# A change to a kernel

A Trainium2 kernel in raw Bass. Each change is traced through the code before it is run; then its result is given, and at the end why.

## The inputs

From the reference program:

~~~python
kernel_name = 'mk_flamingo_gated_d2_seqx_r2_d05e49'
~~~

The reference program's inputs, by name, type and shape:

~~~text
x: float32 [2, 2048, 512]
ctx_1024: float32 [2, 77, 512]
mask_BxS2_bf0: bool [2, 77]
g_xattn: float32 [2]
g_ffn: float32 [2]
L0_xattn_W: float32 [512, 512]
L0_xattn_b: float32 [512]
L0_ffn_w_up: float32 [2048, 512]
L0_ffn_w_down: float32 [512, 2048]
L1_xattn_Wq: float32 [512, 512]
L1_xattn_bq: float32 [512]
L1_xattn_Wkv: float32 [512, 1024]
L1_xattn_bkv: float32 [1024]
L1_xattn_Wout: float32 [512, 512]
L1_xattn_bout: float32 [512]
L1_ffn_gate_w: float32 [2048, 512]
L1_ffn_up_w: float32 [2048, 512]
L1_ffn_down_w: float32 [512, 2048]
L1_ffn_s_in: float32 [1]
L1_ffn_s_in_down: float32 [1]
~~~

## The kernel

This version passes the check below. Parts that the changes do not touch are left out, as marked.

~~~python
import numpy as np
import concourse.bass as bass
from concourse import mybir
from contextlib import ExitStack
F32, F16, BF16, F8 = mybir.dt.float32, mybir.dt.float16, mybir.dt.bfloat16, mybir.dt.float8e4
U8, U16, U32 = mybir.dt.uint8, mybir.dt.uint16, mybir.dt.uint32
ALU = mybir.AluOpType
ACT = mybir.ActivationFunctionType
AX = mybir.AxisListType
P = 128
B, S, D = 2, 2048, 512
M = 77
F = 2048
KD = D // P
KF = F // P
TILES = 4
T = TILES * P
GROUPS = B * S // T
HEADS, HD = 16, 32
HC = P // HD
NC = HEADS // HC
BLOCK = 16
PIECES = F * D // (P * F)
# ... lines 24 to 27 left out
FP4_PIECES = [(n, i) for n in range(3) for i in range(PIECES)]
QUANT_PARTS = 5
START1 = (0, 1, 6, 7)
STATS1_AT = {2: (2,), 3: (3,)}
# ... lines 32 to 37 stand in the diff
UP_AT = {T2_AT + 1 + i: i for i in range(UPS_A)}
VAR4_AT = TILES * NC + 1
# ... lines 40 to 65 left out
TAIL_PARTS = ((0, 1), (2,), (3,), (4,))
PREP_SLOTS = SLOT_STATS1
# ... lines 68 to 99 stand in the diff
            return sb(name, [P, n], F32)
        gate_in, tg = cols("gate_in", 4), cols("tg", 4)
# ... lines 102 to 108 left out
        x_sc, x_g, h_sc, h_g, half_cg, kap, kd, cg, kap_s, hs_sc, hs_g = (each[:, i:i + 1] for i in range(11))
        xin = sb("xin", [P, TILES, D], F32)
        xb = sb("xb", [P, TILES, D], F32)
        x3 = sb("x3", [P, TILES, D], F32)
        xt = [sb(f"xt{i}", [P, KD, T], F16) for i in range(2)]
        region = sb("region", [P, 2 * KF * T], F16)
# ... lines 115 to 121 left out
        def f32_at(at, n):
            return region[:, at:at + 2 * n].bitcast(F32)
# ... lines 124 to 134 stand in the diff
        assert at <= 2 * half - 2 * D
        g32 = sb("g32", [P, 2, T], F32)
        sq, acc = sb("sq", [P, T], F32), sb("acc", [P, T], F32)
        on3 = acc[:, :]
# ... lines 139 to 144 left out
        rn, nm1, rs1, rr1 = (cols(n, TILES) for n in ("rn", "nm1", "rs1", "rr1"))
        ms, rms, rr2 = (cols(n, TILES) for n in ("ms", "rms", "rr2"))
# ... lines 147 to 153 stand in the diff
        spare = pair[:, :, :].rearrange("p r f -> p (r f)").bitcast(F32)
        xqt = sb("xqt", [P, TILES, KD, P], BF16)
        hqt = sb("hqt", [P, KF, P], BF16)
        th = sb("th", [P, 2, D], F32)
        NB = F // BLOCK
        amax, sc, ex, sr = (cols(n, NB) for n in ("amax", "sc", "ex", "sr"))
# ... lines 160 to 192 stand in the diff
        sm = {n: ctx.enter_context(nc.semaphore("p_" + n)) for n in names}
        sg = {n: ctx.enter_context(nc.semaphore("g_" + n)) for n in per}
        def tile_at(n, lag):
            t, c = divmod(n - lag, NC)
            return t if c == NC - 1 and 0 <= t < TILES else None
# ... lines 198 to 210 stand in the diff
        @block.sync
# ... lines 212 to 219 stand in the diff
                name = f"loaded_piece{m % 2}"
                w = (gate_w, up_w, down_w)[n]
                if n < 2:
                    load(dst.rearrange("p (c d) -> p c d", c=TILES),
                         w.rearrange("(c p) d -> p c d", p=P)[:, TILES * i:TILES * (i + 1), :], name)
                else:
# ... lines 226 to 231 stand in the diff
                load(dst[:, :], src, "loaded_small")
            sp.sem_inc(sg["stored"], ahead["stored"])
            load(wkv_s, chunks(wkv, KD), "loaded_kv")
# ... lines 235 to 241 stand in the diff
                load(stage_dn[i].rearrange("p (k d) -> p k d", k=KF // 2),
# ... lines 243 to 250 stand in the diff
                    sp.wait_ge(sm["ctx_done"], 2)
                else:
                    sp.wait_ge(sm["wmax_part"], m - 1)
                load_piece(piece_in[m % 2], n, i, m)
# ... lines 255 to 267 stand in the diff
                    want(sp, made, g, CHUNKS * (t + 1))
                    if t >= 2 and i == 0:
                        want(sp, "dn", g, t - 1)
                    sp.dma_start_transpose(ht[i][:, t % 2], hn[i][:, t % 2]).then_inc(sg[done], 16)
            for m, (n, i) in enumerate(FP4_PIECES):
                if m < 2:
                    sp.wait_ge(sm["wmax_part"], len(FP4_PIECES) - 1 + m)
                else:
                    sp.wait_ge(sm["piece_read"], m - 1)
# ... lines 277 to 279 left out
                if m in HT_AFTER:
                    turn_ht(0, HT_AFTER[m])
# ... lines 282 to 289 stand in the diff
                    want(sp, "xqt", g, 16)
                sp.dma_start_transpose(xqt[:, 2 * h:2 * h + 2].rearrange("p t k c -> p (t k) c"),
                                       hq[:, 2 * h * D:2 * (h + 1) * D]).then_inc(sg["xqt"], 16)
            def turn_h(g, t):
# ... lines 294 to 296 left out
                sp.dma_start_transpose(hqt[:, :, :], hq[:, :]).then_inc(sg["hqt"], 16)
            def turn_last(g, a):
                want(sp, "hq", g, TILES + a)
                want(sp, "gu", g)
                sp.dma_start_transpose(last_t[:, a * KF // 2:(a + 1) * KF // 2, :],
                                       hq[:, 2 * a * D:2 * (a + 1) * D]).then_inc(sm[f"last_turn{a}"], 16)
            def store(g, b):
                want(sp, "out4", g, 2 * b + 2)
                sp.dma_start(out_g_ap[g, b], x3[:, 2 * b:2 * b + 2, :]).then_inc(sg["stored"], 16)
            def turns(g, g1, g2):
# ... lines 307 to 312 left out
                if g1 is not None:
# ... lines 314 to 327 stand in the diff
                    for a in range(2):
# ... lines 329 to 334 left out
        def _(pool):
            eng = nc.gpsimd
            eng.memset(ident[:, :], 0.0).then_inc(sm["pool_step"], 1)
            eng.memset(powers[:, 0, :], -0.5).then_inc(sm["pool_step"], 1)
            eng.memset(powers[:, 1, :], 0.5).then_inc(sm["pool_step"], 1)
            pool.wait_ge(sm["pool_step"], 3)
# ... lines 341 to 343 left out
            eng.tensor_tensor(w_o[1][:, :, :], spare_w, w_o[0][:, :, :], ALU.subtract).then_inc(sm["wout_lo"], 1)
            pool.wait_ge(sm["tern_part"], 2)
            eng.tensor_tensor(wsum[:, 1:2], wsum[:, 1:2], wsum[:, 2:3], ALU.add).then_inc(sm["pool_step"], 1)
            pool.wait_ge(sm["pool_step"], 4)
# ... lines 348 to 351 left out
            def root(stage, g):
                want(pool, f"var{stage}", g)
                eng.tensor_tensor(rstd[:, 0, :], ve[:, 0, :], powers[:, 0, :], ALU.pow).then_inc(sg[f"rstd{stage}"], 1)
            def root1(g, a):
# ... lines 356 to 370 stand in the diff
                for s in range(UP_SLOTS):
                    t, n = divmod(s, CHUNKS)
                    ns = slice(n * D, (n + 1) * D)
# ... lines 374 to 376 left out
                    eng.tensor_tensor(hn[1][:, t % 2, ns], g32[:, s % 2, :], hn[0][:, t % 2, ns],
                                      ALU.subtract).then_inc(sg["hl"], 1)
# ... lines 379 to 400 left out
        def _(act):
# ... lines 402 to 432 left out
            def up(g, s):
# ... lines 434 to 440 left out
                eng.activation(hn[0][:, t % 2, n * D:(n + 1) * D], bank[s % 2][:, :], ACT.Gelu).then_inc(sg["hh"], 1)
                want(act, "g32", g, s + 1)
                eng.activation(sq[:, :], g32[:, s % 2, :], ACT.Square,
                               accum_out=ssq[:, t, n:n + 1]).then_inc(sg["sq"], 1)
            def tanh4(g, u):
# ... lines 446 to 457 stand in the diff
                    want(act, "ql", g, c - 1)
                eng.activation(q32[:, c % 2, :], bank[2 + c % 2][:, :], ACT.Identity,
                               bias=bq[:, c:c + 1]).then_inc(sg["q32"], 1)
                eng.activation(qt[0][:, c, :], bank[2 + c % 2][:, :], ACT.Identity,
                               bias=bq[:, c:c + 1]).then_inc(sg["qh"], 1)
# ... lines 463 to 474 stand in the diff
                    m = n - 2
# ... lines 476 to 483 stand in the diff
                if t is not None:
                    want(act, "ott", g, t + 1)
                    if t:
                        want(act, "out3", g, t)
                    eng.activation(ot[0], bank[3][:, :].rearrange("p (k t) -> p k t", k=KD),
                                   ACT.Copy).then_inc(sg["oth"], 1)
# ... lines 490 to 519 left out
        def _(dve):
            eng = nc.vector
            steps = [0]
            def done(ins):
                steps[0] += 1
                ins.then_inc(sm["dve_step"], 1)
            def settle():
                dve.wait_ge(sm["dve_step"], steps[0])
            def split(hi, lo, src):
# ... lines 529 to 543 stand in the diff
                                       b0[:, c:c + 1], None, ALU.add))
            settle()
            eng.memset(th[0:1, 0, 0:1], 0.0).then_inc(sm["ctx_done"], 1)
# ... lines 547 to 554 left out
            done(eng.tensor_copy(crow[0:1], hi2[0:1]))
            dve.wait_ge(sm["loaded_q"], 16)
# ... lines 557 to 563 stand in the diff
                settle()
                split(vals0[0][:, b, :], vals0[1][:, b, :], sq[0:M, :])
                settle()
# ... lines 567 to 575 stand in the diff
            for c in range(NC):
                done(eng.tensor_scalar(kt, bank[c // 2][:, 256 * (c % 2):256 * (c % 2) + B * M], bk[:, c:c + 1], HD ** -0.5,
                                       ALU.add, ALU.mult))
                settle()
                for i in range(2):
                    for j in range(HC):
                        rows = slice(HD * j, HD * (j + 1))
# ... lines 583 to 585 left out
                        else:
                            done(eng.tensor_tensor(keys1[1][rows, :, c, j, :], src, keys1[0][rows, :, c, j, :], ALU.subtract))
                    settle()
# ... lines 589 to 595 stand in the diff
                dve.wait_ge(sm[name], 16 * len(stages))
# ... lines 597 to 623 left out
            def norm(stage, g, src, tiles=range(TILES)):
                want(dve, f"rstd{stage}", g, 1 + tiles[0] // 2 if stage == 1 else None)
                scale = rstd[:, 0, :]
                if stage == 2:
# ... lines 628 to 636 left out
                    scale = rn[:, :]
                for t in tiles:
                    eng.tensor_scalar(xn[:, t, :], src[:, t, :], mv[:, 0, t, 0:1], scale[:, t:t + 1],
                                      ALU.subtract, ALU.mult).then_inc(sg[f"xn{stage}"], 1)
            def x_lo(stage, g, t):
                want(dve, f"xh{stage}", g, t + 1)
                sl = slice(t * P, (t + 1) * P)
# ... lines 644 to 656 stand in the diff
                        norm_stats(1, g, (2, 3))
# ... lines 658 to 665 left out
                if (u := tile1_at(n, 4)) is not None:
                    want(dve, "p1h", g, u + 1)
                    eng.tensor_tensor(pt1[1][:, u % 2, :], bank[u % 2][0:M, P:2 * P], pt1[0][:, u % 2, :],
                                      ALU.subtract).then_inc(sg["p1l"], 1)
# ... lines 670 to 728 left out
            def quantise(src, scale, gain, parts, last, piece=None, tiles=range(TILES)):
                nt = len(tiles)
                bs, fs = (slice(tiles[0] * n, (tiles[0] + nt) * n) for n in (NB // 4, D))
                peaks, sc_, ex_, sr_ = (a[:, bs] for a in (amax, sc, ex, sr))
# ... lines 733 to 739 stand in the diff
                if 0 in parts:
                    done(eng.tensor_reduce(peaks, blocks, AX.X, ALU.max, apply_absolute_value=True))
# ... lines 742 to 759 left out
                if 4 in parts:
# ... lines 761 to 763 left out
                    eng.tensor_tensor(hq_pairs, pairs, wide, ALU.mult).then_inc(last, 1)
# ... lines 765 to 772 left out
                quantise(src, x_sc[:, :], x_g[:, :], parts, sg["xq"], tiles=(2 * a, 2 * a + 1))
# ... lines 774 to 789 stand in the diff
                    if t:
                        want(dve, "hqt", g, 16 * t)
# ... lines 792 to 794 left out
            def out4(g, t, b=7):
                want(dve, "dn4", g, t + 1)
                eng.scalar_tensor_tensor(x3[:, t, :], bank[b][:, :], kd[:, :], x3[:, t, :], ALU.mult,
                                         ALU.add).then_inc(sg["out4"], 1)
            def prepare(m, q):
                n, i = FP4_PIECES[m]
                if q == PREPS[0][1]:
                    if i == 0:
                        block_scales(kept_w[n], th[:, 0, :], th[:, 1, :], kept_w[n], scale_w[n],
# ... lines 804 to 811 stand in the diff
                eng.tensor_reduce(nm3[:, n % 2, :], bank[4 + n % 2][:, 0:HC * M].rearrange("p (h m) -> p h m", h=HC),
                                  AX.X, ALU.max, negate=True).then_inc(sg["nm3"], 1)
            def attend(g, n):
                t = tile_at(n, 5)
                if t is not None:
# ... lines 817 to 838 stand in the diff
                    eng.tensor_tensor(ot[1], bank[3][:, :].rearrange("p (k t) -> p k t", k=KD), ot[0],
                                      ALU.subtract).then_inc(sg["otl"], 1)
                t = tile_at(n, 9)
                if t is not None:
# ... lines 843 to 845 left out
                    eng.scalar_tensor_tensor(x3[:, t, :], bank[3][:, :], tg[:, 1:2], xb[:, t, :],
                                             ALU.mult, ALU.add).then_inc(sg["x3"], 1)
# ... lines 848 to 935 left out
                eng.tensor_reduce(wmax[:, n:n + 1], kept_w[n], AX.X, ALU.max).then_inc(sm["wmax_all"], 1)
# ... lines 937 to 959 left out
            scalar(h_g[:, :], kap[:, :], SHRINK, ALU.mult)
# ... lines 961 to 968 stand in the diff
            g = GROUPS - 1
# ... lines 970 to 1002 left out
        def _(pe):
            mm, tr = nc.tensor.matmul, nc.tensor.transpose
            def product(out, pairs):
                for n, (lhs, rhs) in enumerate(pairs):
                    last = mm(out, lhs, rhs, start=(n == 0), stop=(n == len(pairs) - 1))
                return last
            pe.wait_ge(sm["loaded_w0t"], 2 * 16)
            for c in range(KD):
                cs = slice(c * P, (c + 1) * P)
                last = product(bank[6 + c // 2][:, 256 * (c % 2):256 * (c % 2) + B * M],
                               [(w0t_s[:, k, cs], ct[:, k, :]) for k in range(KD)])
            last.then_inc(sm["ctx_psum"], 1)
            pe.wait_ge(sm["loaded_w0"], 16)
            pe.wait_ge(sm["ctx_done"], 1)
            for c in range(KD):
                product(bank[2 + c // 2][:, 256 * (c % 2):256 * (c % 2) + B * M],
# ... lines 1019 to 1028 stand in the diff
            last.then_inc(sm["ctx_psum"], 1)
            pe.wait_ge(sm["tern_done"], 3)
# ... lines 1031 to 1038 stand in the diff
                    want(pe, "x1", g, t + 3)
                elif stage == 3:
                    want(pe, "hh", g)
                for k in range(KD):
                    last = tr(state_bank(stage, t)[:, k * P:(k + 1) * P], xn[:, t, k * P:(k + 1) * P], ident[:, :])
                last.then_inc(sg[f"tr{stage}"], 1)
            def stage1(g, n):
                if (u := tile1_at(n, 2)) is not None:
                    b = u // 2
                    want(pe, "xl1", g, u + 1)
                    sl = slice(u * P, (u + 1) * P)
# ... lines 1050 to 1088 left out
            def down(g, t, q, first, halves=(0, 1)):
# ... lines 1090 to 1095 left out
                for f in [4 * q + 2 * h + j for h in halves for j in range(2)]:
                    for i in range(2):
                        last = mm(bank[2 + t % 2][:, :], ht[i][:, t % 2, f, :], w_dn[:, f, :],
                                  start=(f == 0 and i == 0), stop=(f == KF - 1 and i == 1))
                if q == 3 and 1 in halves:
# ... lines 1101 to 1124 stand in the diff
                if q == 0:
                    want(pe, "qh", g + 1)
                    want(pe, "hqt", g)
                for k in range(4 * q, 4 * q + 4):
                    last = mm(bank[3][:, :], hqt[:, k, :], w_down[:, k, :], start=(k == 0), stop=(k == KF - 1))
                if q == 3:
                    last.then_inc(sg["dn4"], 1)
# ... lines 1132 to 1141 left out
            def scores(g, n):
# ... lines 1143 to 1148 left out
                if n >= 2:
                    want(pe, "p3", g, n - 1)
# ... lines 1151 to 1158 stand in the diff
                if 4 <= n <= TILES * NC + 3:
# ... lines 1160 to 1184 stand in the diff
                    want(pe, "on3", g, t + 1)
# ... lines 1186 to 1189 left out
                    for k in range(KD):
                        last = tr(bank[3][:, k * P:(k + 1) * P], on3[:, k * P:(k + 1) * P], ident[:, :])
                    last.then_inc(sg["ott"], 1)
# ... lines 1193 to 1228 left out
                    if s4 is not None and s in DOWN4_LAST:
                        down4(s4, DOWN4_LAST[s])
# ... lines 1231 to 1238 stand in the diff
            g = GROUPS - 1
            phase_a(g, None)
# ... lines 1241 to 1246 left out
            for k in range(KF):
                if k % (KF // 2) == 0:
                    pe.wait_ge(sm[f"last_turn{2 * k // KF}"], 16)
                last = mm(bank[7][:, :], last_t[:, k, :], w_down[:, k, :], start=(k == 0), stop=(k == KF - 1))
            last.then_inc(sg["dn4"], 1)
def kernel(x, ctx_1024, mask_BxS2_bf0, g_xattn, g_ffn, L0_xattn_W, L0_xattn_b, L0_ffn_w_up, L0_ffn_w_down,
# ... lines 1253 to 1256 left out
    def rows(a, n):
        return np.broadcast_to(a, (n,) + a.shape)
    def by_chunk(a):
        return a.reshape(KD, P).T
    ctx_1024 = np.asarray(ctx_1024)
# ... lines 1262 to 1268 stand in the diff
        w_up_t=np.asarray(L0_ffn_w_up).T, w_dn_t=np.asarray(L0_ffn_w_down).T,
        wq=L1_xattn_Wq, bq_c=by_chunk(np.asarray(L1_xattn_bq)),
        wkv=L1_xattn_Wkv, bk_c=by_chunk(bkv[:D]), bv_r=rows(bkv[D:], M),
# ... lines 1272 to 1282 left out
~~~

## The check

Each version is built for the chip and then run in the instruction-level simulator with its race detector on. The run must end, and the outputs must be finite and agree with the reference within bounds. A version can fail by a data race, a semaphore race, a deadlock, NaN or inf, wrong values, a read of memory that it has not written, or a refusal by the build. The simulator fills memory that was never written with NaN and refuses most reads of bytes that still belong to an earlier tile.

## Change 1, to the kernel above

~~~diff
--- before.py
+++ after.py
@@ -32,6 +32,7 @@
 NORM1_AT = 5
 LATE_QUANT, LATE_DOWN, LATE_OUT = 2, (4, 5, 6, 7), 8
 VAR2_AT = START1[-1] + 7
+STATS1_STEP = max(STATS1_AT)
 NORM2_AT = VAR2_AT + 2
 T2_AT = NORM2_AT + 1
 UPS_A = 8
@@ -68,32 +69,33 @@
 PREPS = [(m, q) for m in range(len(FP4_PIECES)) for q in range(2, QUANT_PARTS)]
 PREP_AT = {s: PREPS[len(PREPS) * s // PREP_SLOTS:len(PREPS) * (s + 1) // PREP_SLOTS] for s in range(PREP_SLOTS)}
 POOL_MS = {UPS_A + 5: 0, UP_SLOTS: 1}
-ROOT4_AFTER = UPS_A - 4
+ROOT4_AFTER = UPS_A - 2
 HT_AFTER = {3: 0, 4: 1, 6: 2, 8: 3}
+WT_AT = [16 * (TILES * min(m, 2 * PIECES) + max(m - 2 * PIECES, 0)) for m in range(len(FP4_PIECES) + 1)]
+WT_DONE = WT_AT[-1]
 RADD = bass.bass_isa.ReduceOp.add
 RMAX = bass.bass_isa.ReduceOp.max
-def build(nc, x, ctx_t, ctx_n, mask, gates, s_in_r, w0, w0_t, b0_c, w_up_t, w_dn_t, wq, bq_c, wkv, bk_c,
+def build(nc, x, ctx_t, ctx_n, mask, mask_t, gates, s_in_r, w0, w0_t, b0_c, w_up_t, w_dn_t, wq, bq_c, wkv, bk_c,
           bv_r, wout, bout_r, gate_w, up_w, down_w, out):
     with ExitStack() as ctx:
         def sb(name, shape, dt):
             return ctx.enter_context(nc.sbuf_tensor(name, shape, dt))
         w_up = sb("w_up", [P, KD, F], F8)
         w_dn = sb("w_dn", [P, KF, D], F8)
-        w_gate = sb("w_gate", [P, KF, D], BF16)
-        w_gup = sb("w_gup", [P, KF, D], BF16)
+        w_gate = sb("w_gate", [P, KD, F], BF16)
+        w_gup = sb("w_gup", [P, KD, F], BF16)
         w_down = sb("w_down", [P, KF, D], BF16)
         w_q = [sb(f"w_q{i}", [P, KD, D], F16) for i in range(2)]
         w_o = [sb(f"w_o{i}", [P, KD, D], F16) for i in range(2)]
         keys0 = [sb(f"keys0{i}", [P, KD, B, M], F16) for i in range(2)]
         vals0 = [sb(f"vals0{i}", [M, B, D], F16) for i in range(2)]
         keys1 = [sb(f"keys1{i}", [P, B, NC, HC, M], F16) for i in range(2)]
-        vals1 = [sb(f"vals1{i}", [M, B, D], F16) for i in range(2)]
+        vals1 = [sb(f"vals1{i}", [M, B, HEADS, HD + 1], F16) for i in range(2)]
         row_one = sb("row_one", [P, P], F16)
         crow = sb("crow", [P, B, M], F16)
-        row_one_b = sb("row_one_b", [P, P], BF16)
-        mrow = sb("mrow", [P, B, HC, M], BF16)
         borow = sb("borow", [P, D], F16)
         ident = sb("ident", [P, P], F32)
+        ident_h = sb("ident_h", [P, P], F16)
         ones = sb("ones", [P, 1], F32)
         powers = sb("powers", [P, 2, TILES], F32)
         def cols(name, n):
@@ -124,11 +126,12 @@
         qt = [region[:, i * KD * T:(i + 1) * KD * T].rearrange("p (c t) -> p c t", c=NC) for i in range(2)]
         q32 = f32_at(2 * KD * T, 2 * T).rearrange("p (r t) -> p r t", r=2)
         at = 2 * KD * T + 4 * T
-        pt3 = [region[:, at + i * 2 * HC * P:at + (i + 1) * 2 * HC * P].rearrange("p (r h t) -> p r h t", r=2, h=HC)
-               for i in range(2)]
+        pt3 = region[:, at:at + 4 * HC * P].rearrange("p (r i h t) -> p r i h t", r=2, i=2, h=HC)
         xn = f32_at(half, TILES * D).rearrange("p (t d) -> p t d", t=TILES)
         at = half + 2 * TILES * D
         p3 = f32_at(at, 2 * HC * M).rearrange("p (r h m) -> p r h m", r=2, h=HC)
+        at += 4 * HC * M
+        ph3 = region[:, at:at + 4 * HC * M].rearrange("p (r i h m) -> p r i h m", r=2, i=2, h=HC)
         at += 4 * HC * M
         ot = [region[:, 2 * half - (2 - i) * D:2 * half - (1 - i) * D].rearrange("p (k t) -> p k t", k=KD)
               for i in range(2)]
@@ -147,7 +150,8 @@
         ssq = sb("ssq", [P, TILES, CHUNKS], F32)
         ve2, sdev = sb("ve2", [P, 2, TILES], F32), sb("sdev", [P, 2, TILES], F32)
         nm3 = sb("nm3", [P, 2, HC], F32)
-        rs3, rr3 = sb("rs3", [P, 2, HEADS], F32), cols("rr3", HEADS)
+        rr3 = cols("rr3", HEADS)
+        keep_t, counts, ctm_mean = cols("keep_t", B), cols("counts", B), sb("ctm_mean", [P, KD, B], F32)
         hid = sb("hid", [P, F], F32)
         pair = sb("pair", [P, 2, F], F16)
         code_all, hq = pair[:, 0, :], pair[:, 1, :].bitcast(BF16)
@@ -160,33 +164,35 @@
         sc_b = sb("sc_b", [P, 2 * NB], BF16)
         flat_down, flat_hqt = (a[:, :, :].rearrange("p a d -> p (a d)") for a in (w_down, hqt))
         last_t = xqt[:, :, :, :].rearrange("p t k c -> p (t k) c")
-        xqt_all = xqt[:, :, :, :].rearrange("p t k c -> p (t k c)")
         xqt_rows = xqt[:, :, :, :].rearrange("p t k c -> p t (k c)")
         NW = PIECES * NB
         kept_w = [a[:, at:at + 2 * NW].bitcast(F32) for a, at in ((flat_down, 0), (flat_down, 2 * NW), (flat_hqt, 0))]
         scale_w = [a[:, at:at + 2 * NW] for a, at in ((flat_down, 4 * NW), (flat_down, 6 * NW), (flat_hqt, 2 * NW))]
         kept = [kept_w[n][:, i * NB:(i + 1) * NB] for n, i in FP4_PIECES]
         scale_b = [scale_w[n][:, 2 * i * NB:2 * (i + 1) * NB] for n, i in FP4_PIECES]
-        piece_codes = (hq[:, :], xqt_all)
         piece_in = (hid[:, :], x3[:, :, :].rearrange("p t d -> p (t d)"))
         ct = xb[:, 0:2, :].rearrange("p a d -> p (a d)")[:, 0:KD * B * M].rearrange("p (k n) -> p k n", k=KD)
         et = g32[:, :, :].rearrange("p a d -> p (a d)")[:, 0:KD * B * M].rearrange("p (k n) -> p k n", k=KD)
-        mask_b = xqt_rows[0:1, 2, :].bitcast(U8)[:, 0:B * M].rearrange("p (b m) -> p b m", b=B)
+        mask_b = xqt_rows[:, 2, :].bitcast(U8)[:, 0:B * M].rearrange("p (b m) -> p b m", b=B)
+        mask_c = xqt_rows[0:M, 2, :].bitcast(U8)[:, B * M:B * M + B]
+        keep = xqt_rows[:, 3, :].bitcast(F32)[:, 0:B * M].rearrange("p (b m) -> p b m", b=B)
+        ctm = hqt[:, :, :].rearrange("p a d -> p (a d)").bitcast(F32)[:, 0:KD * B * M].rearrange(
+            "p (k n) -> p k n", k=KD)
         w0_s = stage_w[:, 0:2048].rearrange("p (k d) -> p k d", k=KD)
         w0t_s = stage_w[:, 2048:4096].rearrange("p (k d) -> p k d", k=KD)
         wkv_s = stage_w[:, 4096:8192].rearrange("p (k d) -> p k d", k=KD)
         spare_w = spare.rearrange("p (k d) -> p k d", k=KD)
         hid_w = hid[:, :].rearrange("p (k d) -> p k d", k=KD)
         bank = [ctx.enter_context(nc.psum_tensor(f"bank{i}", [P, D], F32)) for i in range(8)]
-        names = ("pool_step pool_const dve_step loaded_small loaded_w0 loaded_w0t loaded_b0 loaded_kv loaded_q "
+        names = ("pool_step pool_split pool_const dve_step loaded_small loaded_mask mask_done loaded_w0 loaded_w0t loaded_b0 loaded_kv loaded_q "
                  "loaded_o loaded_up loaded_dn loaded_piece0 loaded_piece1 split wout_hi wout_lo ctx_psum ctx_done tern_part tern_done wsum_all "
-                 "wmax_part wmax_all piece_read piece_codes wt_even wt_odd last_turn0 last_turn1 tanh_done").split()
-        per = dict(xin0=16, xin1=16, var1=2, var2=1, var3=1, var4=2, rstd1=2, rstd2=1, rstd3=1, rstd4=2,
+                 "wmax_part wmax_all piece_read piece_codes wt_done last_turn0 last_turn1 tanh_done").split()
+        per = dict(xin=32, var1=2, var2=1, var3=1, var4=2, rstd1=2, rstd2=1, rstd3=1, rstd4=2,
                    xn1=4, xn2=4, xn3=4, tr1=4, tr2=4, tr3=4, xh1=4, xh2=4, xh3=4, xl1=4, xl2=4, xl3=4,
                    sc1=4, nm1=4, ex1=4, p1t=4, p1h=4, p1l=4, o1=4, x1=4,
                    up=16, g32=16, hh=16, hl=16, sq=16, ms=2, rms=2, ht_even=64, ht_odd=64, dn=4, x2=4,
                    qp=4, q32=4, qh=4, ql=4, sc3=16, nm3=16, p3=16, p3t=16, p3h=16,
-                   p3l=16, o3=16, on3=4, ott=4, oth=4, otl=4, out3=4, x3=4,
+                   ps3=16, o3=16, on3=4, ott=4, oth=4, otl=4, out3=4, x3=4,
                    xq=2, xqt=32, gu=16, th=16, gate=16, hg=16, hid=16, hq=4, hqt=64, dn4=4,
                    out4=4, stored=32)
         ahead = dict(stored=per["stored"])
@@ -198,13 +204,16 @@
         def tile1_at(n, lag):
             return START1.index(n - lag) if n - lag in START1 else None
         def state_bank(stage, t):
-            return bank[t % 2 + (4 if stage == 2 and t >= 2 else 0)]
+            return bank[(0, 1, 4, 6)[t] if stage == 2 else t % 2]
         def want_ht(eng, g, t):
             want(eng, ("ht_even", "ht_odd")[t % 2], g, 32 * (t // 2 + 1))
         def want(eng, name, g, k=None):
             eng.wait_ge(sg[name], g * per[name] + (per[name] if k is None else k) + ahead.get(name, 0))
-        def gu_bank(u, i):
-            return 4 + (2 * u + i) % 3
+        def o3_heads(c):
+            flat = bank[2][:, HC * (HD + 1) * c:HC * (HD + 1) * (c + 1)] if c < NC - 1 else bank[5][:, D - HC * (HD + 1):D]
+            return flat.rearrange("p (h e) -> p h e", h=HC)
+        def turned3(m):
+            return bank[6 + m % 2][0:M, :].bitcast(F16).rearrange("p (i h t) -> p i h t", i=2, h=HC)
         x_g_ap = x.rearrange("b (g t p) d -> g b p t d", t=TILES // B, p=P)
         out_g_ap = out.rearrange("b (g t p) d -> g b p t d", t=TILES // B, p=P)
         block = ctx.enter_context(nc.Block())
@@ -212,8 +221,9 @@
         def _(sp):
             def load(dst, src, name):
                 sp.dma_start(dst, src).then_inc(sm[name], 16)
-            def load_x(g, b):
-                sp.dma_start(xin[:, 2 * b:2 * b + 2, :], x_g_ap[g, b]).then_inc(sg[f"xin{b}"], 16)
+            def load_x(g):
+                for b in range(B):
+                    sp.dma_start(xin[:, 2 * b:2 * b + 2, :], x_g_ap[g, b]).then_inc(sg["xin"], 16)
             def chunks(w, k):
                 return w.rearrange("(k p) d -> p k d", k=k)
             def load_piece(dst, n, i, m):
@@ -226,6 +236,8 @@
                     load(dst, w[i * P:(i + 1) * P, :], name)
             load(ct.rearrange("p k (b m) -> p k b m", b=B), ctx_t.rearrange("(k p) b m -> p k b m", p=P), "loaded_w0t")
             load(w0t_s, chunks(w0_t, KD), "loaded_w0t")
+            load(mask_b, mask, "loaded_mask")
+            load(mask_c, mask_t, "loaded_mask")
             load(b0[:, :], b0_c, "loaded_b0")
             load(w0_s, chunks(w0, KD), "loaded_w0")
             for dst, src in ((gate_in, gates), (s_in, s_in_r), (bq, bq_c), (bk, bk_c)):
@@ -235,7 +247,6 @@
             load(x3[0:M, 0:2, :], ctx_n, "loaded_kv")
             load(x3[0:M, 2, :], bv_r, "loaded_kv")
             load(x3[0:2, 3, :], bout_r, "loaded_kv")
-            load(mask_b, mask, "loaded_kv")
             load(hid_w, chunks(wq, KD), "loaded_q")
             load(spare.rearrange("p (k d) -> p k d", k=KD), chunks(wout, KD), "loaded_o")
             for i in range(2):
@@ -243,8 +254,7 @@
                      chunks(w_dn_t, KF)[:, i * KF // 2:(i + 1) * KF // 2, :], "loaded_dn")
             sp.wait_ge(sm["ctx_psum"], 3)
             load(stage_w.rearrange("p (k f) -> p k f", k=KD), chunks(w_up_t, KD), "loaded_up")
-            for b in range(B):
-                load_x(0, b)
+            load_x(0)
             sp.wait_ge(sm["split"], 1)
             for m, (n, i) in enumerate(FP4_PIECES):
                 if m < 2:
@@ -255,13 +265,13 @@
             def turn(m):
                 n, i = FP4_PIECES[m]
                 sp.wait_ge(sm["piece_codes"], m + 1)
-                done = ("wt_even", "wt_odd")[m % 2]
                 if n == 2:
-                    sp.dma_start_transpose(w_down[:, :, i * P:(i + 1) * P], piece_codes[m % 2]).then_inc(sm[done], 16)
+                    sp.dma_start_transpose(w_down[:, :, i * P:(i + 1) * P], hq[:, :]).then_inc(sm["wt_done"], 16)
                 else:
-                    sp.dma_start_transpose((w_gate, w_gup)[n][:, TILES * i:TILES * (i + 1), :]
-                                           .rearrange("p c (k j) -> p (c k) j", j=P),
-                                           piece_codes[m % 2]).then_inc(sm[done], 16)
+                    for t in range(TILES):
+                        c = TILES * i + t
+                        sp.dma_start_transpose((w_gate, w_gup)[n][:, :, c * P:(c + 1) * P],
+                                               hq[:, t * D:(t + 1) * D]).then_inc(sm["wt_done"], 16)
             def turn_ht(g, t):
                 done = ("ht_even", "ht_odd")[t % 2]
                 for i, made in enumerate(("hh", "hl")):
@@ -282,8 +292,7 @@
             for m in (-2, -1):
                 turn(len(FP4_PIECES) + m)
             want(sp, "x2", 0)
-            for b in range(B):
-                load_x(1, b)
+            load_x(1)
             def turn_x(g, h):
                 want(sp, "xq", g, h + 1)
                 if h:
@@ -314,14 +323,11 @@
                     turn_ht(g1, 2)
                     turn_ht(g1, 3)
                 turn_h(g, 1)
-                if g2 is not None:
-                    want(sp, "x2", g1, 2)
-                    load_x(g2, 0)
+                store(g, 0)
                 turn_h(g, 2)
                 if g2 is not None:
                     want(sp, "x2", g1)
-                    load_x(g2, 1)
-                store(g, 0)
+                    load_x(g2)
                 if g1 is not None:
                     turn_h(g, 3)
                 else:
@@ -356,15 +362,29 @@
                 want(pool, "var1", g, a + 1)
                 ts = slice(2 * a, 2 * a + 2)
                 eng.tensor_tensor(rstd[:, 0, ts], ve[:, 0, ts], powers[:, 0, ts], ALU.pow).then_inc(sg["rstd1"], 1)
+            def root2(g):
+                want(pool, "var2", g)
+                eng.tensor_tensor(sdev[:, :, :], ve2[:, :, :], powers[:, :, :], ALU.pow).then_inc(sg["rstd2"], 1)
+            def split3(g, n):
+                want(pool, "p3", g, n + 1)
+                if n >= 2:
+                    want(pool, "p3t", g, n - 1)
+                eng.tensor_copy(ph3[:, n % 2, 0], p3[:, n % 2]).then_inc(sm["pool_split"], 1)
+                pool.wait_ge(sm["pool_split"], TILES * NC * g + n + 1)
+                eng.tensor_tensor(ph3[:, n % 2, 1], p3[:, n % 2], ph3[:, n % 2, 0],
+                                  ALU.subtract).then_inc(sg["ps3"], 1)
             def root4(g, a):
                 want(pool, "var4", g, a + 1)
                 eng.tensor_tensor(rstd[:, 1, 2 * a:2 * a + 2], ve[:, 1, 2 * a:2 * a + 2], powers[:, 0, 0:2],
                                   ALU.pow).then_inc(sg["rstd4"], 1)
             def phase_a(g3, g1):
-                if g1 is not None:
-                    root1(g1, 1)
-                    want(pool, "var2", g1)
-                    eng.tensor_tensor(sdev[:, :, :], ve2[:, :, :], powers[:, :, :], ALU.pow).then_inc(sg["rstd2"], 1)
+                for n in range(TILES * NC):
+                    if g1 is not None and n == STATS1_STEP:
+                        root1(g1, 1)
+                    if g1 is not None and n == VAR2_AT:
+                        root2(g1)
+                    if g3 is not None:
+                        split3(g3, n)
                 if g3 is not None:
                     root4(g3, 0)
             def phase_b(g, s4):
@@ -446,12 +466,12 @@
                 want(act, "gate", g, u + 1)
                 if u >= 2:
                     want(act, "hid", g, u - 1)
-                eng.activation(th[:, u % 2, :], bank[gu_bank(u, 0)][:, :], ACT.Tanh, scale=half_cg[:, :]).then_inc(sg["th"], 1)
+                eng.activation(th[:, u % 2, :], bank[4][:, :], ACT.Tanh, scale=half_cg[:, :]).then_inc(sg["th"], 1)
             def silu4(g, u):
                 want(act, "gate", g, u + 1)
                 if u >= 2:
                     want(act, "hid", g, u - 1)
-                eng.activation(th[:, u % 2, :], bank[gu_bank(u, 0)][:, :], ACT.Silu, scale=cg[:, :]).then_inc(sg["th"], 1)
+                eng.activation(th[:, u % 2, :], bank[4][:, :], ACT.Silu, scale=cg[:, :]).then_inc(sg["th"], 1)
             def query(g, c):
                 want(act, "qp", g, c + 1)
                 if c >= 2:
@@ -463,12 +483,10 @@
             def powers_of(g, n):
                 want(act, "nm3", g, n + 1)
                 if n >= 2:
-                    want(act, "p3t", g, n - 1)
-                t, c = divmod(n, NC)
+                    want(act, "ps3", g, n - 1)
                 for j in range(HC):
-                    h = HC * c + j
                     last = eng.activation(p3[:, n % 2, j, :], bank[4 + n % 2][:, j * M:(j + 1) * M], ACT.Exp,
-                                          bias=nm3[:, n % 2, j:j + 1], accum_out=rs3[:, t % 2, h:h + 1])
+                                          bias=nm3[:, n % 2, j:j + 1])
                 last.then_inc(sg["p3"], 1)
             def attend(g, n):
                 if 2 <= n <= TILES * NC + 1:
@@ -476,8 +494,7 @@
                     want(act, "p3t", g, m + 1)
                     if m >= 2:
                         want(act, "o3", g, m - 1)
-                    eng.activation(pt3[0][0:M, m % 2], bank[6 + m % 2][0:M, :].rearrange("p (h t) -> p h t", h=HC),
-                                   ACT.Copy).then_inc(sg["p3h"], 1)
+                    eng.activation(pt3[0:M, m % 2], turned3(m), ACT.Copy).then_inc(sg["p3h"], 1)
                 if 0 < n < TILES * NC:
                     powers_of(g, n)
                 t = tile_at(n, 6)
@@ -529,15 +546,37 @@
                 done(eng.tensor_copy(hi, src))
                 settle()
                 done(eng.tensor_tensor(lo, src, hi, ALU.subtract))
-            for a in (row_one, crow, borow, keys1[0], keys1[1], mrow, row_one_b):
+            for a in (row_one, crow, borow, keys1[0], keys1[1]):
                 done(eng.memset(a[:], 0.0))
             done(eng.memset(ones[:, :], 1.0))
             settle()
             done(eng.memset(row_one[0:2, :], 1.0))
-            done(eng.memset(row_one_b[0:1, :], 1.0))
             dve.wait_ge(sm["loaded_b0"], 16)
             for i in range(2):
                 done(eng.tensor_copy(b0_two[:, :, i], b0[:, :]))
+            dve.wait_ge(sm["loaded_mask"], 2 * 16)
+            done(eng.tensor_scalar(keep, mask_b, -1.0, 1.0, ALU.mult, ALU.add))
+            done(eng.tensor_scalar(keep_t[0:M, :], mask_c, -1.0, 1.0, ALU.mult, ALU.add))
+            settle()
+            done(eng.tensor_reduce(counts[:, :], keep, AX.X, ALU.add))
+            settle()
+            done(eng.reciprocal(counts[:, :], counts[:, :]))
+            dve.wait_ge(sm["loaded_w0t"], 2 * 16)
+            ctm_b, ct_b = (a.rearrange("p k (b m) -> p k b m", b=B) for a in (ctm, ct))
+            keep_k = keep.unsqueeze(1).to_broadcast([P, KD, B, M])
+            mean_k = ctm_mean[:, :, :].unsqueeze(3).to_broadcast([P, KD, B, M])
+            done(eng.tensor_tensor(ctm_b, ct_b, keep_k, ALU.mult))
+            settle()
+            done(eng.tensor_reduce(ctm_mean[:, :, :], ctm_b, AX.X, ALU.add))
+            settle()
+            done(eng.tensor_tensor(ctm_mean[:, :, :], ctm_mean[:, :, :],
+                                   counts[:, :].unsqueeze(1).to_broadcast([P, KD, B]), ALU.mult))
+            settle()
+            done(eng.tensor_tensor(ctm_b, ct_b, mean_k, ALU.subtract))
+            settle()
+            done(eng.tensor_tensor(ctm_b, ctm_b, keep_k, ALU.mult))
+            settle()
+            eng.tensor_tensor(ctm_b, ctm_b, mean_k, ALU.add).then_inc(sm["mask_done"], 1)
             dve.wait_ge(sm["ctx_psum"], 1)
             for c in range(KD):
                 done(eng.tensor_scalar(et[:, c, :], bank[6 + c // 2][:, 256 * (c % 2):256 * (c % 2) + B * M],
@@ -557,7 +596,7 @@
             done(eng.tensor_copy(w_q[0][:, :, :], hid_w))
             settle()
             eng.tensor_tensor(w_q[1][:, :, :], hid_w, w_q[0][:, :, :], ALU.subtract).then_inc(sm["split"], 1)
-            dve.wait_ge(sm["loaded_kv"], 5 * 16)
+            dve.wait_ge(sm["loaded_kv"], 4 * 16)
             dve.wait_ge(sm["tanh_done"], 1)
             for b in range(B):
                 done(eng.tensor_scalar(sq[0:M, :], x3[0:M, b, :], tg[0:M, 0:1], None, ALU.mult))
@@ -567,9 +606,8 @@
             split(xqt_rows[0:2, 0, :].bitcast(F16), borow[0:2, :], x3[0:2, 3, :])
             settle()
             done(eng.tensor_copy(borow[0:1, :], xqt_rows[0:1, 0, :].bitcast(F16)))
-            for h in range(HC):
-                done(eng.tensor_scalar(mrow[0:1, :, h, :], mask_b, -3e38, 10.0, ALU.mult, ALU.mult))
-            settle()
+            dve.wait_ge(sm["pool_const"], 1)
+            done(eng.tensor_copy(ident_h[:, :], ident[:, :]))
             dve.wait_ge(sm["ctx_psum"], 3)
             dve.wait_ge(sm["loaded_small"], 4 * 16)
             kt = acc[:, 0:B * M]
@@ -589,7 +627,13 @@
             for b in range(B):
                 done(eng.tensor_tensor(sq[0:M, :], bank[4 + b][0:M, :], x3[0:M, 2, :], ALU.add))
                 settle()
-                split(vals1[0][:, b, :], vals1[1][:, b, :], sq[0:M, :])
+                done(eng.tensor_scalar(sq[0:M, :], sq[0:M, :], keep_t[0:M, b:b + 1], None, ALU.mult))
+                settle()
+                split(vals1[0][:, b, :, 0:HD], vals1[1][:, b, :, 0:HD],
+                      sq[0:M, :].rearrange("p (h e) -> p h e", h=HEADS))
+                done(eng.tensor_copy(vals1[0][:, b, :, HD:HD + 1],
+                                     keep_t[0:M, b:b + 1].unsqueeze(1).to_broadcast([M, HEADS, 1])))
+                done(eng.memset(vals1[1][:, b, :, HD:HD + 1], 0.0))
                 settle()
             eng.memset(th[0:1, 0, 0:1], 0.0).then_inc(sm["ctx_done"], 1)
             for n, i, w, name, stages in ((1, 1, w_dn, "loaded_dn", stage_dn), (2, 0, w_up, "loaded_up", [stage_w])):
@@ -644,13 +688,12 @@
                 eng.tensor_tensor(xt[1][:, :, sl], state_bank(stage, t)[:, :].rearrange("p (k t) -> p k t", k=KD),
                                   xt[0][:, :, sl], ALU.subtract).then_inc(sg[f"xl{stage}"], 1)
             def stats1(g):
-                want(dve, "xin0", g)
+                want(dve, "xin", g)
                 for t in (0, 1):
                     tile_stats(1, g, xin, t)
                 norm_stats(1, g, (0, 1))
             def stage1(g, n):
                 if n in STATS1_AT:
-                    want(dve, "xin1", g)
                     for t in STATS1_AT[n]:
                         tile_stats(1, g, xin, t)
                     if STATS1_AT[n][-1] == TILES - 1:
@@ -733,7 +776,7 @@
                 sc_b_ = sc_b[:, 2 * bs.start:2 * bs.stop]
                 if piece is not None:
                     sr_, sc_b_ = kept[piece], scale_b[piece]
-                code, hq_ = code_all[:, fs], (hq if piece is None else piece_codes[piece % 2])[:, fs]
+                code, hq_ = code_all[:, fs], hq[:, fs]
                 tops = src.bitcast(BF16).rearrange("p (n two) -> p n two", two=2)[:, :, 1]
                 blocks = src.rearrange("p (b j) -> p b j", j=BLOCK)
                 nb = NB // 4 * nt
@@ -774,16 +817,16 @@
             def hidden(g, u, buf=hid):
                 n = u % 4
                 want(dve, "th", g, u + 1)
-                eng.scalar_tensor_tensor(th[:, u % 2, :], th[:, u % 2, :], 1.0, bank[gu_bank(u, 0)][:, :], ALU.add,
+                eng.scalar_tensor_tensor(th[:, u % 2, :], th[:, u % 2, :], 1.0, bank[4][:, :], ALU.add,
                                          ALU.mult).then_inc(sg["hg"], 1)
                 want(dve, "hg", g, u + 1)
                 want(dve, "gu", g, u + 1)
-                eng.tensor_tensor(buf[:, n * D:(n + 1) * D], th[:, u % 2, :], bank[gu_bank(u, 1)][:, :], ALU.mult).then_inc(sg["hid"], 1)
+                eng.tensor_tensor(buf[:, n * D:(n + 1) * D], th[:, u % 2, :], bank[5][:, :], ALU.mult).then_inc(sg["hid"], 1)
             def hidden_last(g, u, buf):
                 n = u % 4
                 want(dve, "th", g, u + 1)
                 want(dve, "gu", g, u + 1)
-                eng.tensor_tensor(buf[:, n * D:(n + 1) * D], th[:, u % 2, :], bank[gu_bank(u, 1)][:, :], ALU.mult).then_inc(sg["hid"], 1)
+                eng.tensor_tensor(buf[:, n * D:(n + 1) * D], th[:, u % 2, :], bank[5][:, :], ALU.mult).then_inc(sg["hid"], 1)
             def quant4(g, t, parts, buf=hid):
                 want(dve, "hid", g, 4 * t + 4)
                 if QUANT_PARTS - 1 in parts:
@@ -804,8 +847,8 @@
                                      wsc[:, n:n + 1], wg[:, n:n + 1])
                     j = len(FP4_PIECES) + m
                     dve.wait_ge(sm[f"loaded_piece{m % 2}"], 16 * (j // 2 + 1))
-                if q == QUANT_PARTS - 1 and m >= 2:
-                    dve.wait_ge(sm[("wt_even", "wt_odd")[m % 2]], 16 * (m // 2))
+                if q == QUANT_PARTS - 1 and m:
+                    dve.wait_ge(sm["wt_done"], WT_AT[m])
                 quantise(piece_in[m % 2], None, None, [q], sm["piece_codes"], m)
             def row_max(g, n):
                 want(dve, "sc3", g, n + 1)
@@ -817,22 +860,19 @@
                     want(dve, "o3", g, NC * t + NC)
                     if t:
                         want(dve, "ott", g, t)
-                    eng.tensor_tensor(on3[:, :].rearrange("p (h e) -> p h e", h=HEADS),
-                                      bank[2][:, :].rearrange("p (h e) -> p h e", h=HEADS),
-                                      rr3[:, :].unsqueeze(2).to_broadcast([P, HEADS, HD]),
+                    n0 = HEADS - HC
+                    first = bank[2][:, 0:n0 * (HD + 1)].rearrange("p (h e) -> p h e", h=n0)
+                    done(eng.reciprocal(rr3[:, 0:n0], first[:, :, HD]))
+                    done(eng.reciprocal(rr3[:, n0:HEADS], o3_heads(NC - 1)[:, :, HD]))
+                    settle()
+                    heads = on3[:, :].rearrange("p (h e) -> p h e", h=HEADS)
+                    done(eng.tensor_tensor(heads[:, 0:n0], first[:, :, 0:HD],
+                                           rr3[:, 0:n0].unsqueeze(2).to_broadcast([P, n0, HD]), ALU.mult))
+                    eng.tensor_tensor(heads[:, n0:HEADS], o3_heads(NC - 1)[:, :, 0:HD],
+                                      rr3[:, n0:HEADS].unsqueeze(2).to_broadcast([P, HC, HD]),
                                       ALU.mult).then_inc(sg["on3"], 1)
                 if 2 <= n < TILES * NC:
                     row_max(g, n)
-                if 3 <= n <= TILES * NC + 2:
-                    m = n - 3
-                    want(dve, "p3h", g, m + 1)
-                    eng.tensor_tensor(pt3[1][0:M, m % 2], bank[6 + m % 2][0:M, :].rearrange("p (h t) -> p h t", h=HC),
-                                      pt3[0][0:M, m % 2], ALU.subtract).then_inc(sg["p3l"], 1)
-                t = tile_at(n, 3)
-                if t is not None:
-                    want(dve, "p3", g, NC * t + NC)
-                    done(eng.reciprocal(rr3[:, :], rs3[:, t % 2, :]))
-                    settle()
                 t = tile_at(n, 7)
                 if t is not None:
                     want(dve, "oth", g, t + 1)
@@ -961,8 +1001,7 @@
             scalar(kd[:, :], inv[:, 2:3], tg[:, 3:4], ALU.mult)
             phase_b(0, None)
             dve.wait_ge(sm["piece_read"], len(FP4_PIECES))
-            for turned in ("wt_even", "wt_odd"):
-                dve.wait_ge(sm[turned], 16 * len(FP4_PIECES) // 2)
+            dve.wait_ge(sm["wt_done"], WT_DONE)
             for g in range(GROUPS - 1):
                 phase_a(g, g + 1)
                 phase_b(g + 1, g)
@@ -1019,10 +1058,11 @@
                         [(w0_s[:, k, c * P:(c + 1) * P], et[:, k, :]) for k in range(KD)])
             product(bank[6][0:2, 0:B * M],
                     [(b0_two[:, k, :], et[:, k, :]) for k in range(KD)]).then_inc(sm["ctx_psum"], 1)
-            pe.wait_ge(sm["loaded_kv"], 5 * 16)
+            pe.wait_ge(sm["loaded_kv"], 4 * 16)
+            pe.wait_ge(sm["mask_done"], 1)
             for c in range(NC):
                 product(bank[c // 2][:, 256 * (c % 2):256 * (c % 2) + B * M],
-                        [(wkv_s[:, k, c * P:(c + 1) * P], ct[:, k, :]) for k in range(KD)])
+                        [(wkv_s[:, k, c * P:(c + 1) * P], ctm[:, k, :]) for k in range(KD)])
             for b in range(B):
                 last = product(bank[4 + b][0:M, :],
                                [(ct[:, k, b * M:(b + 1) * M], wkv_s[:, k, D:2 * D]) for k in range(KD)])
@@ -1031,8 +1071,10 @@
             def x_t(stage, g, t):
                 want(pe, f"xn{stage}", g, t + 1)
                 if t >= 2 and stage == 2:
-                    if g:
+                    if g and t == 2:
                         want(pe, "p3", g - 1)
+                    elif g:
+                        want(pe, "p3h", g - 1, TILES * NC - 1)
                 elif t >= 2:
                     want(pe, *(("x1", g, t - 1) if stage == 1 else (f"xl{stage}", g, t - 1)))
                 elif stage == 2:
@@ -1101,24 +1143,20 @@
                     last.then_inc(sg["dn"], 1)
             def gate_up(g, u):
                 t, n = divmod(u, 4)
-                for i, w in enumerate((w_gate, w_gup)):
-                    if i == 0 and u >= 2:
-                        want(pe, "hid", g, u - 1)
-                    if i == 1 and u:
-                        want(pe, "th" if g == GROUPS - 1 else "hg", g, u)
+                ns = slice(n * D, (n + 1) * D)
+                for i, (w, read) in enumerate(((w_gate, "hg"), (w_gup, "hid"))):
+                    if u:
+                        want(pe, "th" if read == "hg" and g == GROUPS - 1 else read, g, u)
                     if n == 0 and t % 2 == 0 and i == 0:
                         want(pe, "xqt", g, 16 * (t // 2 + 1))
                     if u == 0 and i == 0:
-                        want(pe, "p3", g)
+                        want(pe, "on3", g)
                         if g + 1 < GROUPS:
                             want(pe, "xl2", g + 1)
-                    if u == 1 and i == 0:
-                        want(pe, "p3l", g)
-                    last = product(bank[gu_bank(u, i)][:, :].rearrange("p (c j) -> p c j", j=P),
-                                   [(xqt[:, t, k, :], w[:, 4 * n:4 * n + 4, k * P:(k + 1) * P]) for k in range(KD)])
+                    last = product(bank[4 + i][:, :], [(xqt[:, t, k, :], w[:, k, ns]) for k in range(KD)])
                     last.then_inc(sg["gate" if i == 0 else "gu"], 1)
             def down4(g, t):
-                want(pe, *(("out4", g, t) if t else ("p3l", g)))
+                want(pe, *(("out4", g, t) if t else ("p3h", g)))
                 want(pe, "hqt", g, 16 * (t + 1))
                 product(bank[7][:, :], [(hqt[:, k, :], w_down[:, k, :]) for k in range(KF)]).then_inc(sg["dn4"], 1)
             def late_down(g, q):
@@ -1151,8 +1189,8 @@
                 sl = slice(t * P, (t + 1) * P)
                 k_hi, k_lo = (a[:, b, c].rearrange("p h m -> p (h m)") for a in keys1)
                 product(bank[4 + n % 2][:, 0:HC * M],
-                        [(qt[0][:, c, sl], k_hi), (qt[0][:, c, sl], k_lo), (qt[1][:, c, sl], k_hi),
-                         (row_one_b[:, :], mrow[:, b].rearrange("p h m -> p (h m)"))]).then_inc(sg["sc3"], 1)
+                        [(qt[0][:, c, sl], k_hi), (qt[0][:, c, sl], k_lo),
+                         (qt[1][:, c, sl], k_hi)]).then_inc(sg["sc3"], 1)
             def attend(g, n):
                 if 2 <= n < TILES * NC:
                     scores(g, n)
@@ -1160,25 +1198,25 @@
                     m = n - 4
                     t, c = divmod(m, NC)
                     b = t // 2
-                    want(pe, "p3l", g, m + 1)
+                    want(pe, "p3h", g, m + 1)
                     if c == 0 and t:
                         want(pe, "on3", g, t)
                     for j in range(HC):
                         h = HC * c + j
-                        es = slice(h * HD, (h + 1) * HD)
-                        last = product(bank[2][:, es], [(pt3[0][0:M, m % 2, j, :], vals1[0][:, b, es]),
-                                                        (pt3[0][0:M, m % 2, j, :], vals1[1][:, b, es]),
-                                                        (pt3[1][0:M, m % 2, j, :], vals1[0][:, b, es])])
+                        last = product(o3_heads(c)[:, j, :], [(pt3[0:M, m % 2, 0, j, :], vals1[0][:, b, h, :]),
+                                                              (pt3[0:M, m % 2, 0, j, :], vals1[1][:, b, h, :]),
+                                                              (pt3[0:M, m % 2, 1, j, :], vals1[0][:, b, h, :])])
                     last.then_inc(sg["o3"], 1)
                 if 2 <= n <= TILES * NC + 1:
                     m = n - 2
-                    want(pe, "p3", g, m + 1)
+                    want(pe, "ps3", g, m + 1)
                     if m >= 2:
-                        want(pe, "p3l", g, m - 1)
+                        want(pe, "p3h", g, m - 1)
                     elif m == 1 and g:
                         want(pe, "out4", g - 1, TILES - 1)
-                    for j in range(HC):
-                        last = tr(bank[6 + m % 2][0:M, j * P:(j + 1) * P], p3[:, m % 2, j, :], ident[:, :])
+                    for i in range(2):
+                        for j in range(HC):
+                            last = tr(turned3(m)[:, i, j, :], ph3[:, m % 2, i, j, :], ident_h[:, :])
                     last.then_inc(sg["p3t"], 1)
                 t = tile_at(n, 6)
                 if t is not None:
@@ -1231,8 +1269,7 @@
             phase_a(None, 0)
             phase_b(0, None)
             pe.wait_ge(sm["piece_codes"], len(FP4_PIECES))
-            for turned in ("wt_even", "wt_odd"):
-                pe.wait_ge(sm[turned], 16 * len(FP4_PIECES) // 2)
+            pe.wait_ge(sm["wt_done"], WT_DONE)
             for g in range(GROUPS - 1):
                 phase_a(g, g + 1)
                 phase_b(g + 1, g)
@@ -1262,7 +1299,7 @@
     bkv = np.asarray(L1_xattn_bkv)
     arrays = dict(
         x=x, ctx_t=ctx_1024.transpose(2, 0, 1), ctx_n=ctx_1024.transpose(1, 0, 2),
-        mask=np.asarray(mask_BxS2_bf0)[None],
+        mask=rows(np.asarray(mask_BxS2_bf0), P), mask_t=np.asarray(mask_BxS2_bf0).T,
         gates=rows(np.concatenate([np.asarray(g_xattn), np.asarray(g_ffn)]), P),
         s_in_r=rows(np.concatenate([np.asarray(L1_ffn_s_in), np.asarray(L1_ffn_s_in_down)]), P),
         w0=L0_xattn_W, w0_t=np.asarray(L0_xattn_W).T, b0_c=by_chunk(np.asarray(L0_xattn_b)),
~~~

### Trace

1. The hunks in order.
- Constants: `STATS1_STEP` = 3, `ROOT4_AFTER` = 6, `WT_AT`, `WT_DONE`. New input `mask_t`.
- `w_gate`, `w_gup` become [P,KD,F]. `vals1` gains a 33rd column per head. `mrow`, `row_one_b` go, `ident_h` comes.
- `pt3` becomes one view, `ph3` is new in `region`.
- `rs3` goes; `keep_t`, `counts`, `ctm_mean` come.
- `mask_b`, `mask_c`, `keep` lie in `xqt`, `ctm` in `hqt`. `piece_codes` buffers go.
- Semaphores: `xin`=32, `ps3`, `pool_split`, `loaded_mask`, `mask_done`, `wt_done`.
- `state_bank(2,·)` = 0,1,4,6. `o3_heads` uses banks 2 and 5, `turned3` banks 6 and 7 as F16.
- SP: `load_x(g)`, mask loads, `turn` from `hq`, stores reordered.
- Pool: `root2`, `split3`, looped `phase_a`.
- ACT: gate on bank 4, no `accum_out`, one `pt3` copy.
- DVE: mask prelude, `vals1`, `stats1`, `hidden`, `prepare`, `attend`.
- PE: `ctm` for keys, `x_t`, `gate_up`, `down4`, `scores`, `attend`.
- Host: `mask` broadcast, `mask_t`.

2. Constants. PIECES = 2048·512/(128·2048) = 4, so there are 12 pieces. GROUPS = 8, NC = 4, HC = 4. `WT_AT` runs 0, 64, …, 512 at m=8, then 528, 544, 560, and 576 = `WT_DONE`. `turn` issues four DMAs for n<2 (64) and one for n=2 (16), which gives the same totals. Does `turn(m+1)` overlap `turn(m)` on `wt_done`? It needs `piece_codes ≥ m+2`, and DVE part 4 of piece m+1 waits for `WT_AT[m+1]`, the full count of turns 0..m. Each wait is a complete total. The call of `turn(m)` in the SP loop is left out (lines 277–279). The tail `for m in (-2,-1)` suggests a lag of two: `turn(0)` follows the `piece_read ≥ 1` wait at m=2. Where `piece_read` is raised is left out, so a cycle cannot be shown.

3. Region layout, in F16 elements. half = KF·T = 8192. `pt3` lies at 6144..8192, `xn` at 8192..12288, `p3` takes 4·4·77 = 1232 to 13520, `ph3` goes to 14752. The assert limit is 16384 − 1024 = 15360, so it holds. The `ph3` rows are 77 elements, so some start on 2-byte boundaries, which is legal for F16.

4. PSUM shapes. `o3_heads(c)` for c=0..2 covers columns 0..396 of bank 2. c=3 covers bank 5, columns 512−132 = 380..512. Scores use columns 0..308 of banks 4 and 5. `turned3` is 1024 F16 columns, 2·4·128, one bank. Each transpose writes 128 aligned F16 elements, the even aligned form that the Trainium skill, "PSUM — Partial Sum Buffer", says lands at its own address.

5. Bank 5 is now shared by odd scores and the last head group. Do two engines meet there? The same PSUM page states that two engines in one bank and quadrant collide even on disjoint columns. All these accesses cover 128 partitions.
PE step n issues `scores(n)`, the o3 product m=n−4, then transposes m=n−2. c=3 occurs at m=3, so n=7. There `scores(7)` writes bank 4+7%2 = 5 and increments `sc3` to 8. The o3 product for m=3 follows into bank 5, columns 380..512, after `want(pe,"p3h",g,4)` only.
DVE `row_max(7)` waits `sc3 ≥ 8` and reads `bank[5][:, 0:308]`. The `sc3` increment sits on the scores matmul, ahead of the twelve o3 matmuls. `p3h ≥ 4` comes from ACT's copy at step 5, long before `row_max(7)`. No printed wait orders the PE write against the DVE read, nor against ACT's `powers_of(7)`, which waits `nm3 ≥ 8`. DVE starts reading as PE starts writing. The same pattern recurs at n=11 and n=15.

6. The DVE read of bank 5 in `attend`. `tile_at(n,5)` gives t=0 at n=8. It waits `o3 ≥ 4` and reads `o3_heads(3)`, then increments `on3`. ACT at step 7 reads bank 5 for `powers_of(7)`. DVE waits on nothing from `p3` now, since the block with `want(dve,"p3",g,NC*t+NC)` is removed. So ACT and DVE can read bank 5 together. PE's `scores(9)` writes bank 5 at n=9 after `p3 ≥ 8`. The step-8 wait `want(pe,"on3",g,1)` for c==0, t=1 precedes it, so that pair is ordered. `start=True` in scores clears bits only, and each o3 product is complete before the next start, so the data itself survives.

7. Group 0 runs `phase_a(None,0)` first without attention. The first n=7 with attention is in `phase_a(0,1)`. Are earlier faults present?

8. Prelude. `keep` is `xqt_rows[:,3]` as 256 F32, 154 used. `mask_c` uses bytes 154..156 of tile 2, disjoint from `mask_b`. `loaded_mask ≥ 32` is the full count. `reciprocal(counts)` has no `settle()` directly after it. One multiply follows, then `settle()`, before `counts` is read. `ctm` takes 616 of 1024 F32 and is written in full before `mask_done`. `loaded_kv` now has wkv plus three loads, 64, as both waits say. `kept_w[2]` aliases `hqt`, and its writer is left out. A batch with every key masked would make `counts` 0, which the printed inputs do not show. `ident_h` is copied after `pool_const ≥ 1`; later `settle()` calls precede `ctx_done`.

9. `xin`. Both DMAs of `load_x(g)` add to one semaphore and `stats1` waits g·32+32, the full total. `load_x(g2)` follows `want(sp,"x2",g1)`, after group g1's wait has passed, so totals do not mix.

10. `split3`. Pool reads `p3` after `p3 ≥ n+1` and overwrites `ph3[n%2]` after `p3t ≥ n−1`. Its subtract waits `pool_split ≥ 16g+n+1`, matching one increment per call. All operands are in SBUF. ACT overwrites `p3[n%2]` after `ps3 ≥ n−1`. `root1` at n=3 needs `var1` from DVE step 3, and `split3(0..2)` come before it. `root2` at n = VAR2_AT = 14 precedes `split3(14)`; PE needs `ps3 ≥ 15` only at step 16. The order inside DVE's `phase_a` is left out.

11. State banks. T2_AT = 17. For t=2, bank 4 waits `p3` full. For t=3, bank 6 waits `p3h ≥ 15`, the copy of m=14, the last use of bank 6. `down4` on bank 7 waits `p3h` 16. `gate_up` waits `on3` full before banks 4 and 5, then `hg` or `th` for bank 4 and `hid` for bank 5. These close on their waits.

12. Values. Masked keys become the mean key, whose score cannot exceed the row maximum of unmasked keys. Their values and sum column are zeroed by `keep_t`, so the softmax is preserved.

13. Weighing. The conflict of step 5 has no ordering line on any schedule, and step 6 adds a second one. Both depend on bank-level detection, since the columns are disjoint. An earlier deadlock or build refusal in left-out lines is possible but not shown. The forecast is a PSUM bank conflict on bank 5 at n=7 of `phase_a(0,1)`.

Verdict before the run: it fails with a data race (chance of passing: 14 in 100).

### Result

The version failed with a data race.

~~~text
PsumBankConflict: PSUM bank conflict (core 0): DVE READ(bank5) and the earlier PE WRITE(bank5) both use PSUM bank 5, partitions 0-31, and nothing orders them: the earlier instruction is PE instruction #638 and engine DVE is only synchronized with PE instructions through #626.
Prior Instruction I-9834 :  PE Matmult out=[dt.float32@bank5_set+479:[[512, 128], [1, 33]]] in=[dt.float16@vals10_set+495:[[1056, 77], [1, 33]], dt.float16@region_set+8064:[[16384, 77], [1, 128]]] start_tensor_calc=False stop_tensor_calc=True tile_size=(128, 128) tile_position=(0, 0)  update:S[g_o3]++1
Current Instruction I-4991 : DVE TensorReduce wait:S[g_sc3]>=8 out=[dt.float32@nm3_set+4:[[8, 128], [1, 4]]] in=[dt.float32@bank5_set:[[512, 128], [77, 4], [1, 77]]] op=AluOpType.max axis=AxisListType.X negate=True  update:S[g_nm3]++1
~~~

## Trying a fix

Step 5 found it: DVE's `row_max(7)`, waiting `S[g_sc3]>=8`, meets PE #638, the o3 product, in `bank5`; synchronization reaches only #626. The last head group needs a bank whose scores are already consumed: bank 4, guarded both ways, with stage 2's tile moved to bank 5.

~~~diff
--- before.py
+++ after.py
@@ -205,5 +205,5 @@
             return START1.index(n - lag) if n - lag in START1 else None
         def state_bank(stage, t):
-            return bank[(0, 1, 4, 6)[t] if stage == 2 else t % 2]
+            return bank[(0, 1, 5, 6)[t] if stage == 2 else t % 2]
         def want_ht(eng, g, t):
             want(eng, ("ht_even", "ht_odd")[t % 2], g, 32 * (t // 2 + 1))
@@ -211,5 +211,5 @@
             eng.wait_ge(sg[name], g * per[name] + (per[name] if k is None else k) + ahead.get(name, 0))
         def o3_heads(c):
-            flat = bank[2][:, HC * (HD + 1) * c:HC * (HD + 1) * (c + 1)] if c < NC - 1 else bank[5][:, D - HC * (HD + 1):D]
+            flat = bank[2][:, HC * (HD + 1) * c:HC * (HD + 1) * (c + 1)] if c < NC - 1 else bank[4][:, D - HC * (HD + 1):D]
             return flat.rearrange("p (h e) -> p h e", h=HC)
         def turned3(m):
@@ -1193,4 +1193,6 @@
                          (qt[1][:, c, sl], k_hi)]).then_inc(sg["sc3"], 1)
             def attend(g, n):
+                if 2 * NC <= n < TILES * NC and n % NC == 0:
+                    want(pe, "on3", g, n // NC - 1)
                 if 2 <= n < TILES * NC:
                     scores(g, n)
@@ -1200,4 +1202,6 @@
                     b = t // 2
                     want(pe, "p3h", g, m + 1)
+                    if c == NC - 1:
+                        want(pe, "p3", g, min(n, TILES * NC))
                     if c == 0 and t:
                         want(pe, "on3", g, t)
~~~

At n=7 the product waits for `p3` 7, so `scores(6)` is consumed; `scores(8)` then waits for `on3` 1, and `scores(12)` for 2. Stage 2 tile 2 in bank 5 follows the full `p3`, and `gate_up` waits for `on3` and `xl2`. These waits look back to earlier steps, so a new cycle seems unlikely. Left-out bank uses, or a second fault hidden by the first, remain the main risk. Chance of passing: 72 in 100.

The patched version passed the check.

The run confirms that the bank 5 fault is gone and no deadlock follows, though the patched version was not run on a chip. It is a cure and keeps the change. It adds an order that the shared bank needs: `scores(8)` and `scores(12)` wait for `on3`. "These waits look back to earlier steps" is false of `on3`: DVE raises it at n=8 itself, before `row_max(8)`, so no cycle closes. Leaving the last group in bank 5 and swapping the scores' banks would need the same guards, and is untested.

## Why change 1 failed

The rule comes from the Trainium skill, "PSUM — Partial Sum Buffer": two engines in one bank and quadrant collide even on disjoint columns. On a chip (not run), an overlap raises `PSUM_COLLISION`, and colliding reads mostly return wrong data.

Before the change, 16 heads of 32 columns filled exactly the 512 of `bank[2]`, so no product entered a scores bank. At 33 columns they need 528, which pushed the last group out.

The trace in hindsight. Step 5 decided it and named the reported pair at n=7.

Step 5 is false in "nor against ACT's `powers_of(7)`". ACT's `attend` at n=7 first waits `o3` ≥ 4 (m=5), the increment on the m=3 product, so that pair is ordered.

Step 6's pair, DVE's read of `o3_heads(3)` beside `powers_of(7)`, is likely real, but no run reported it. The removed wait, `p3` ≥ 4 for t=0, would not have ordered it, since `powers_of(7)` raises `p3` to 8. The patched version orders the matching pair in bank 4: the m=3 product waits for `p3` ≥ 7, and DVE's read waits for that product.

Steps 2, 3 (`half`), 8 and 10 rested on left-out lines. The results settle step 13's doubts: detection is per bank, the build accepted the kernel, and no deadlock came first or stood behind the fault.

To carry over. When a change places a new matmul output in spare columns of a PSUM bank already in use, list every engine that touches that bank at each loop step. Check that any two accesses by different engines to the same bank and quadrant, two reads included, are ordered by a wait one way or the other, whatever columns they touch.
